# A change to a kernel

A Trainium2 kernel in Tile for eight cores. Each change is traced through the code before it is run; then its result is given, and at the end why.

## The inputs

From the reference program:

~~~python
kernel_name = 'mk_decoder_preln_d1_seqx_r4_de38f0'
~~~

The reference program's inputs, by name, type and shape, before any split over the cores:

~~~text
x: bfloat16 [2, 1024, 256]
ctx_768: bfloat16 [2, 64, 192]
L0_attn_Wq: bfloat16 [256, 256]
L0_attn_Wk: bfloat16 [256, 256]
L0_attn_Wv: bfloat16 [256, 256]
L0_attn_Wo: bfloat16 [256, 256]
L0_attn_W_down_kv: bfloat16 [256, 64]
L0_attn_W_up_k: bfloat16 [64, 256]
L0_attn_W_up_v: bfloat16 [64, 256]
L0_xattn_q_w: bfloat16 [256, 256]
L0_xattn_q_b: bfloat16 [256]
L0_xattn_kv_w: bfloat16 [192, 512]
L0_xattn_kv_b: bfloat16 [512]
L0_xattn_proj_w: bfloat16 [256, 256]
L0_xattn_proj_b: bfloat16 [256]
L0_ffn_Wr: bfloat16 [256, 16]
L0_ffn_Wg: bfloat16 [16, 256, 128]
L0_ffn_Wu: bfloat16 [16, 256, 128]
L0_ffn_Wd: bfloat16 [16, 128, 256]
L0_ffn_Sg: bfloat16 [256, 256]
L0_ffn_Su: bfloat16 [256, 256]
L0_ffn_Sd: bfloat16 [256, 256]
~~~

## The kernel

This version passes the check below.

~~~python
import ml_dtypes
import numpy as np
import concourse.bass as bass
from concourse import mybir
from concourse.libnrt import PhysicalAddress, get_dma_mask_from_physical, logical_to_physical_core_id
ACT = mybir.ActivationFunctionType
ALU = mybir.AluOpType
AX = mybir.AxisListType
F32 = mybir.dt.float32
BF = mybir.dt.bfloat16
F16 = mybir.dt.float16
U32 = mybir.dt.uint32
I32 = mybir.dt.int32
L_MIN, L_MAX = 1e-25, 1e32
RATE = 0.01 * 0.01
SHIFT = 30.0
EPS = 1e-5
def input_shard_spec():
    return {"x": ("core_a", None, None), "ctx_768": ("core_a", None, None)}
def _tables():
    j = np.arange(1024, dtype=np.float64)
    f = np.zeros((4, 128, 1160), np.float64)
    for r in range(4):
        up = (j + 256 * r < 1024).astype(np.float64)
        up[:256] = 1.0
        plus = up * np.exp(-RATE * j)
        minus = (1 - up) * np.exp(RATE * (j - 1024))
        cols = np.r_[0:256, 392:1160]
        f[r, :64, cols] = plus[:, None]
        f[r, 64:, cols] = minus[:, None]
        f[r, 64:, 256:384] = np.exp(RATE * j[:128])
        f[r, :, 384:392] = (1.0 / (plus + minus)).reshape(8, 128).T
    i = np.arange(256, dtype=np.float64)
    sg = np.exp(RATE * np.stack([i, -i])) / 16.0
    g = np.repeat(sg, 64, axis=0)
    k = np.arange(128)
    small = np.zeros((128, 154))
    small[:, 0:128] = np.minimum(1.0, np.exp(2 * RATE * (k[:, None] - k[None, :])))
    small[k, 128 + k // 16] = 1
    small[k, 136 + k // 64] = 1
    small[:, 138:154] = np.arange(16)
    sel = np.zeros((128, 4, 2, 64))
    for h in range(8):
        sel[h, h // 2, h % 2, :] = -1
    f32 = lambda a, *s: np.ascontiguousarray(a.reshape(*s), dtype=np.float32)
    return (
        f32(f, 512, 1160),
        f32(g, 128, 256),
        f32(small, 128, 154),
        np.ascontiguousarray(sel.reshape(128, 512)).astype(ml_dtypes.bfloat16),
        np.eye(128, dtype=np.float16),
        np.eye(128).astype(ml_dtypes.bfloat16),
    )
def kernel(tc, ins, outs):
    nc = tc.nc
    out = outs[0]
    V, S, G, T, SP = nc.vector, nc.scalar, nc.gpsimd, nc.tensor, nc.sync
    ftab, gtab, stab, selt, idt, idbt = [
        nc.inline_tensor(a, name=f"tab{n}") for n, a in enumerate(_tables())
    ]
    from contextlib import ExitStack
    with ExitStack() as es:
        cp = es.enter_context(tc.tile_pool(name="const", bufs=1))
        wp = es.enter_context(tc.tile_pool(name="work", bufs=2))
        rt = es.enter_context(tc.tile_pool(name="route", bufs=1))
        fp = es.enter_context(tc.tile_pool(name="ffn", bufs=3))
        pp_ = es.enter_context(tc.tile_pool(name="probs", bufs=10))
        ps_o = es.enter_context(tc.tile_pool(name="ps_o", bufs=1, space=bass.MemoryType.PSUM))
        ps_m = es.enter_context(tc.tile_pool(name="ps_m", bufs=2, space=bass.MemoryType.PSUM))
        es_s = es.enter_context(ExitStack())
        ps_s = es_s.enter_context(tc.tile_pool(name="ps_s", bufs=2, space=bass.MemoryType.PSUM))
        def ctile(shape, dt, name):
            return cp.tile(shape, dt, name=name, tag=name)
        def mps(shape, dt=F32):
            return ps_m.tile(shape, dt, name="mps", tag="mps")
        x = ins["x"]
        pid = SP.partition_id()
        r4 = SP.snap(pid % 4)
        xr = [ctile([128, 2, 256], BF, f"xr{p}") for p in range(4)]
        def load_x(p):
            SP.dma_start(
                out=xr[p][:],
                in_=x[0, bass.ds(((r4 + p) % 4) * 256, 256), :].rearrange("(t p) d -> p t d", p=128),
            )
        def load(eng, shape, src, name, dt=BF):
            t = ctile(shape, dt, name)
            eng.dma_start(out=t[:], in_=src)
            return t
        wupk = ctile([128, 256], BF, "wupk")
        wupv = ctile([128, 256], BF, "wupv")
        fac = ctile([128, 1160], F32, "fac")
        mhalf = ctile([128, 2], F32, "mhalf")
        V.memset(mhalf[:], -0.5)
        ident = load(S, [128, 128], idt[:, :], "ident", F16)
        wk = load(S, [128, 2, 256], ins["L0_attn_Wk"].rearrange("(p j) n -> p j n", j=2), "wk")
        wv = load(S, [128, 2, 256], ins["L0_attn_Wv"].rearrange("(p j) n -> p j n", j=2), "wv")
        load_x(0)
        wd_ = load(G, [128, 2, 64], ins["L0_attn_W_down_kv"].rearrange("(m p) c -> p m c", p=128), "wdn")
        gt = load(G, [128, 256], gtab[:, :], "gt", F32)
        S.dma_start(out=wupk[0:64, :], in_=ins["L0_attn_W_up_k"][:, :])
        wq = load(SP, [128, 2, 256], ins["L0_attn_Wq"].rearrange("(p j) n -> p j n", j=2), "wq")
        small = load(S, [128, 154], stab[:, :], "small", F32)
        wact = ctile([128, 2], F32, "wact")
        S.activation(out=wact[:], in_=mhalf[:], func=ACT.Exp)
        mt, mk, mv_, iota = small[:, 0:128], small[:, 128:136], small[:, 136:138], small[:, 138:154]
        load_x(1)
        load_x(2)
        SP.dma_start(out=fac[:, 0:392], in_=ftab[bass.ds(r4 * 128, 128), 0:392])
        load_x(3)
        SP.dma_start(out=fac[:, 392:1160], in_=ftab[bass.ds(r4 * 128, 128), 392:1160])
        SP.dma_start(out=wupv[0:64, :], in_=ins["L0_attn_W_up_v"][:, :])
        SP.dma_start(out=wupv[64:128, :], in_=ins["L0_attn_W_up_v"][:, :])
        identb = load(SP, [128, 128], idbt[:, :], "identb", BF)
        ctx = load(SP, [64, 192], ins["ctx_768"][0], "ctx")
        kvw = ctile([128, 2, 512], BF, "kvw")
        SP.dma_start(out=kvw[:, 0, :], in_=ins["L0_xattn_kv_w"][0:128, :])
        SP.dma_start(out=kvw[0:64, 1, :], in_=ins["L0_xattn_kv_w"][128:192, :])
        brow = ctile([128, 4, 256], BF, "brow")
        wo = load(SP, [128, 2, 256], ins["L0_attn_Wo"].rearrange("(c p) n -> p c n", p=128), "wo")
        qw = load(SP, [128, 2, 256], ins["L0_xattn_q_w"].rearrange("(p j) n -> p j n", j=2), "qw")
        pw = load(SP, [128, 2, 256], ins["L0_xattn_proj_w"].rearrange("(c p) n -> p c n", p=128), "pw")
        sel = load(SP, [128, 4, 128], selt.rearrange("p (a b) -> p a b", a=4), "sel", BF)
        wr = load(SP, [128, 2, 16], ins["L0_ffn_Wr"].rearrange("(p j) e -> p j e", j=2), "wr")
        sgw = load(SP, [128, 2, 256], ins["L0_ffn_Sg"].rearrange("(p j) n -> p j n", j=2), "sgw")
        suw = load(SP, [128, 2, 256], ins["L0_ffn_Su"].rearrange("(p j) n -> p j n", j=2), "suw")
        sdw = load(SP, [128, 2, 256], ins["L0_ffn_Sd"].rearrange("(c p) n -> p c n", p=128), "sdw")
        wg, wu, wd = [], [], []
        for q in range(4):
            es4 = slice(4 * q, 4 * q + 4)
            wg.append(load(SP, [128, 4, 2, 128], ins["L0_ffn_Wg"][es4].rearrange("e (p j) n -> p e j n", j=2), f"wg{q}"))
            wu.append(load(SP, [128, 4, 2, 128], ins["L0_ffn_Wu"][es4].rearrange("e (p j) n -> p e j n", j=2), f"wu{q}"))
            wd.append(load(SP, [128, 4, 256], ins["L0_ffn_Wd"][es4].rearrange("e f n -> f e n"), f"wd{q}"))
        PEN = mybir.EngineType
        warm = ctile([128, 2], F32, "warm")
        V.memset(warm[:], 1.0)
        G.tensor_tensor(out=warm[:], in0=warm[:], in1=mhalf[:], op=ALU.pow)
        V.memset(wupk[64:128, :], 0.0)
        zer = ctile([128, 512], F16, "zer")
        V.memset(zer[:], 0.0)
        vaug = ctile([128, 8, 16, 17], F16, "vaug")
        V.memset(vaug[:, :, :, 16:17], 1.0)
        def ln_stats(srcs, name):
            n = len(srcs)
            fin = ln_front(srcs, name)
            return fin()
        def ln_front(srcs, name, late=False):
            n = len(srcs)
            st = wp.tile([128, n, 6], F32, name="st" + name, tag="st" + name)
            mv = wp.tile([128, n, 2], F32, name="mvv" + name, tag="mvv" + name)
            ve = wp.tile([128, n], F32, name="ve" + name, tag="ve" + name)
            rs = wp.tile([128, n], F32, name="rs" + name, tag="rs" + name)
            for i in range(n):
                V.bn_stats(out=st[:, i], in_=srcs[i])
            def aggr():
                for i in range(n):
                    V.bn_aggr(out=mv[:, i], in_=st[:, i])
                V.tensor_scalar(out=ve[:], in0=mv[:, :, 1], scalar1=EPS, scalar2=None, op0=ALU.add)
            if not late:
                aggr()
            def fin():
                if late:
                    aggr()
                G.tensor_tensor(out=rs[:], in0=ve[:], in1=mhalf[:, 0:n], op=ALU.pow)
                return [(mv[:, i, 0:1], rs[:, i : i + 1]) for i in range(n)]
            return fin
        def ln_apply(src, mean, rs, name, eng=V):
            xh = wp.tile([128, 256], F16, name="xh" + name, tag="xh" + name)
            eng.tensor_scalar(out=xh[:], in0=src, scalar1=mean, scalar2=rs, op0=ALU.subtract, op1=ALU.mult)
            return xh
        def ln_nb(mean, rs, name):
            nb = wp.tile([128, 1], F32, name="nb" + name, tag="nb" + name)
            V.tensor_scalar(out=nb[:], in0=mean, scalar1=rs, scalar2=-1.0, op0=ALU.mult, op1=ALU.mult)
            return nb
        def ln_apply_act(src, rs, nb, name):
            xh = wp.tile([128, 256], F16, name="xh" + name, tag="xh" + name)
            S.activation(out=xh[:], in_=src, func=ACT.Identity, bias=nb[:], scale=rs)
            return xh
        def ln_T(tp, xh):
            for j in range(2):
                T.transpose(tp[:, j, :], xh[:].rearrange("p (d j) -> p j d", j=2)[:, j, :], ident[:])
        def layernorm_T(src):
            ((mean, rs),) = ln_stats([src], "c")
            xh = ln_apply(src, mean, rs, "c")
            yield
            tp = mps([128, 2, 128], F16)
            ln_T(tp, xh)
            return tp
        xT = [ctile([128, 2, 256], F16, f"xT{p}") for p in range(4)]
        lat = [ctile([128, 256], F16, f"lat{p}") for p in range(4)]
        latb = ctile([128, 128], F16, "latb")
        qT = [ctile([128, 2, 128], F16, f"qT{t}") for t in range(2)]
        qa = [ctile([128, 16, 128], F16, f"qa{t}") for t in range(2)]
        bd = ctile([128, 2, 8, 2, 64], F16, "bd")
        wkvT = ctile([128, 2, 2, 128], F16, "wkvT")
        wkd = ctile([128, 2, 2, 64], F16, "wkd")
        def q_proj(t):
            qp = mps([128, 2, 128])
            for c in range(2):
                for j in range(2):
                    T.matmul(qp[:, c, :], wq[:, j, c * 128 : (c + 1) * 128], xT[0][:, j, t * 128 : (t + 1) * 128], start=(j == 0), stop=(j == 1))
            (V.tensor_copy if t else S.copy)(out=qT[t][:], in_=qp[:])
        def q_absorb(t, g):
            if t == 0 and g < 2:
                qp = ps_o.tile([128, 4, 128], F32, name=f"qp{g}", tag=f"o{g}")
            else:
                qp = mps([128, 4, 128])
            c = g // 2
            for hh in range(4):
                T.matmul(qp[:, hh, :], bd[:, c, 4 * (g % 2) + hh].rearrange("p a c -> p (a c)"), qT[t][:, c, :])
            V.tensor_tensor(out=qa[t][:, 4 * g : 4 * g + 4, :], in0=qp[:], in1=gt[:, t * 128 : (t + 1) * 128].unsqueeze(1).to_broadcast([128, 4, 128]), op=ALU.mult)
        def fcol(p):
            return 0 if p == 0 else 392 + (p - 1) * 256
        def lat_mm(p, cols, dup=False):
            lo, hi = cols
            lp = mps([128, hi - lo])
            for j in range(2):
                T.matmul(lp[:], wkd[:, j].rearrange("p a c -> p (a c)"), xT[p][:, j, lo:hi], start=(j == 0), stop=(j == 1))
            V.tensor_tensor(out=lat[p][:, lo:hi], in0=lp[:], in1=fac[:, fcol(p) + lo : fcol(p) + hi], op=ALU.mult)
            if dup:
                V.tensor_tensor(out=latb[:], in0=lp[:], in1=fac[:, 256:384], op=ALU.mult)
        def v_up(p):
            vp = mps([128, 2, 256])
            for t in range(2):
                T.matmul(vp[:, t, :], lat[p][:, t * 128 : t * 128 + 128], wupv[:])
            V.tensor_tensor(out=vaug[:, 2 * p : 2 * p + 2, :, 0:16], in0=vp[:].rearrange("p t (h d) -> p t h d", d=16), in1=fac[:, 384 + 2 * p : 386 + 2 * p].unsqueeze(2).unsqueeze(3).to_broadcast([128, 2, 16, 16]), op=ALU.mult)
        def dummy(n, rhs=None):
            rhs = zer[:] if rhs is None else rhs
            wt = ps_o.tile([128, 512], F32, name="wt", tag="o1")
            for _ in range(n):
                T.matmul(wt[:, 0 : rhs.shape[-1]], zer[:, 0:128], rhs)
        fins = {}
        def prologue():
            dummy(5)
            tp = ps_s.tile([128, 2, 512], F32, name="s", tag="s")[:, 0].rearrange("p (m j d) -> p m j d", m=2, j=2)
            for m in range(2):
                for j in range(2):
                    T.matmul(tp[:, m, j, :], wk[:, j, m * 128 : (m + 1) * 128], ident[:], start=True, stop=False)
                    T.matmul(tp[:, m, j, :], wv[:, j, m * 128 : (m + 1) * 128], ident[:], start=False, stop=True)
            S.copy(out=wkvT[:], in_=tp)
            upT = mps([128, 2, 64])
            for c in range(2):
                T.matmul(upT[:, c, :], wupk[:, c * 128 : (c + 1) * 128], ident[:, 0:64])
            def mkbd(c):
                V.tensor_tensor(out=bd[:, c, :, 0, :], in0=upT[:, c, :].unsqueeze(1).to_broadcast([128, 8, 64]), in1=mk.unsqueeze(2).to_broadcast([128, 8, 64]), op=ALU.mult)
            def dupbd(c):
                V.tensor_copy(out=bd[:, c, :, 1, :], in_=bd[:, c, :, 0, :])
            dummy(1)
            wps = ps_s.tile([128, 2, 512], F32, name="s", tag="s")[:, 0, 0:128].rearrange("p (j c) -> p j c", j=2)
            for j in range(2):
                for m in range(2):
                    T.matmul(wps[:, j, :], wkvT[:, m, j, :], wd_[:, m, :], start=(m == 0), stop=(m == 1))
            S.copy(out=wkd[:], in_=wps.unsqueeze(2).to_broadcast([128, 2, 2, 64]))
            (s0,) = ln_stats([xr[0][:, 0, :]], "a0")
            (s1,) = ln_stats([xr[0][:, 1, :]], "a1")
            mkbd(0)
            xh0 = ln_apply(xr[0][:, 0, :], *s0, "a0")
            tp0 = mps([128, 2, 128], F16)
            ln_T(tp0, xh0)
            S.copy(out=xT[0][:, :, 0:128], in_=tp0[:])
            xh1 = ln_apply(xr[0][:, 1, :], *s1, "a1")
            tp1 = mps([128, 2, 128], F16)
            ln_T(tp1, xh1)
            dummy(2, xh1[:])
            dupbd(0)
            fin1 = ln_front([xr[1][:, 0, :], xr[1][:, 1, :]], "b1")
            b0, b1 = fin1()
            V.tensor_copy(out=xT[0][:, :, 128:256], in_=tp1[:])
            q_proj(0)
            mkbd(1)
            nbs = [ln_nb(*b, f"b1{i}") for i, b in enumerate((b0, b1))]
            fins[2] = ln_front([xr[2][:, 0, :], xr[2][:, 1, :]], "b2", late=True)
            xb = [ln_apply_act(xr[1][:, i, :], b[1], nbs[i], f"b1{i}") for i, b in enumerate((b0, b1))]
            q_absorb(0, 0)
            lat_mm(0, (128, 256))
            q_absorb(0, 1)
            tr(1, xb)
            dupbd(1)
        sts, xhs = {}, {}
        def st(p):
            sts[p] = fins[p]() if p in fins else ln_stats([xr[p][:, 0, :], xr[p][:, 1, :]], f"b{p}")
        def xh(p):
            xhs[p] = [ln_apply(xr[p][:, i, :], *sts[p][i], f"b{p}{i}", G if p == 3 else V) for i in range(2)]
        def tr(p, xhs):
            tp = mps([128, 2, 256], F16)
            for i in range(2):
                ln_T(tp[:, :, i * 128 : (i + 1) * 128], xhs[i])
            (S.copy if p == 1 else V.tensor_copy)(out=xT[p][:], in_=tp[:])
        o_ps = {}
        def open_o(t):
            o = ps_o.tile([128, 16, 17], F32, name=f"o{t}", tag=f"o{t}")
            T.matmul(o[:].rearrange("p h d -> p (h d)"), zer[:, 0:128], zer[:, 0:272], start=True, stop=False, skip_group_check=True)
            o_ps[t] = o
        sd = [ctile([128, 16, 128], F32, f"sd{t}") for t in range(2)]
        def keys(t, kt):
            return latb[:] if (t == 1 and kt == 0) else lat[kt // 2][:, (kt % 2) * 128 : (kt % 2) * 128 + 128]
        def diag(t, g):
            ds = mps([128, 4, 128]) if t == 0 else ps_o.tile([128, 4, 128], F32, name="ds", tag="o0")
            T.matmul(ds[:].rearrange("p h q -> p (h q)"), keys(t, t), qa[t][:, 4 * g : 4 * g + 4, :].rearrange("p h q -> p (h q)"))
            V.tensor_tensor(out=sd[t][:, 4 * g : 4 * g + 4, :], in0=ds[:], in1=mt.unsqueeze(1).to_broadcast([128, 4, 128]), op=ALU.mult)
        def attn_p(t, kt, half):
            if kt == t:
                src = sd[t][:, 8 * half : 8 * half + 8, :].rearrange("p h q -> p (h q)")
            else:
                s = ps_s.tile([128, 2, 512], F32, name="s", tag="s")
                for gi in range(2):
                    g = 2 * half + gi
                    T.matmul(s[:, gi, :], keys(t, kt), qa[t][:, 4 * g : 4 * g + 4, :].rearrange("p h q -> p (h q)"))
                src = s[:].rearrange("p a n -> p (a n)")
            pr = pp_.tile([128, 8, 128], BF, name="pr", tag="pr")
            S.activation(out=pr[:].rearrange("p h q -> p (h q)"), in_=src, func=ACT.Exp, bias=-SHIFT)
            return pr
        def attn_o(t, kt, half, pr, last):
            for hh in range(8):
                h = half * 8 + hh
                pv_last[0] = T.matmul(o_ps[t][:, h, :], pr[:, hh, :], vaug[:, kt, h, :], start=False, stop=last, skip_group_check=True)
        def attn(t, kt, last):
            for half in range(2):
                attn_o(t, kt, half, attn_p(t, kt, half), last)
        rla = ctile([128, 2, 16], F32, "rla")
        nrm_last, pv_last, marks = [None], [None], []
        def normalise(o, t, name):
            rl = rla[:, t] if name == "a" else wp.tile([128, 16], F32, name="rl", tag="rl")[:]
            V.reciprocal(out=rl, in_=o[:, :, 16])
            on = wp.tile([128, 256], F16, name="on", tag="on")
            V.tensor_tensor(out=on[:].rearrange("p (h d) -> p h d", d=16), in0=o[:, :, 0:16], in1=rl.unsqueeze(2).to_broadcast([128, 16, 16]), op=ALU.mult)
            yield on
            tp = mps([128, 2, 128], F16)
            for c in range(2):
                nrm_last[0] = T.transpose(tp[:, c, :], on[:, c * 128 : (c + 1) * 128], ident[:])
            oT = wp.tile([128, 2, 128], F16, name="oT", tag="oT")
            V.tensor_copy(out=oT[:], in_=tp[:])
            yield
            return oT
        kbd = ctile([128, 2, 512], F16, "kbd")
        vbd = ctile([128, 8, 34], F16, "vbd")
        brow_ld = [(0, ins["L0_xattn_kv_b"][0:256]), (1, ins["L0_xattn_kv_b"][256:512]), (2, ins["L0_xattn_proj_b"][:])]
        mph = [[ctile([128, 128], BF, f"mph{t}{g}") for g in range(2)] for t in range(2)]
        ones = ctile([128, 128], F16, "ones")
        ident4 = ctile([128, 128], F16, "ident4")
        cT = ctile([128, 2, 2, 64], BF, "cT")
        qbb = ctile([128, 2], BF, "qbb")
        qb4 = ctile([128, 2], F32, "qb4")
        qwc = ctile([128, 2, 256], F16, "qwc")
        pwc = ctile([128, 3, 257], F16, "pwc")
        def more_consts():
            G.memset(kvw[64:128, 1, :], 0.0)
            G.memset(brow[:], 0.0)
            for i, src in brow_ld:
                SP.dma_start(out=brow[0:1, i, :], in_=src.unsqueeze(0))
            for g in range(2):
                SP.dma_start(out=qbb[:, g : g + 1], in_=ins["L0_xattn_q_b"][g * 128 : (g + 1) * 128].unsqueeze(1))
            G.memset(ones[:], 1.0)
            G.memset(cT[:], 0.0)
            G.tensor_scalar(out=ident4[:], in0=ident[:], scalar1=0.25, scalar2=None, op0=ALU.mult)
            for t in range(2):
                for g in range(2):
                    G.memset(mph[t][g][:], 0.0)
            for c in range(3):
                centre_pw(c)
        def centre_pw(c):
            src = brow[:, 2, :] if c == 2 else pw[:, c, :]
            pm = wp.tile([128, 256], F32, name="pm", tag="qs")
            w = 128
            G.tensor_tensor(out=pm[:, 0:128], in0=src[:, 0:128], in1=src[:, 128:256], op=ALU.add)
            while w > 1:
                w //= 2
                G.tensor_tensor(out=pm[:, 0:w], in0=pm[:, 0:w], in1=pm[:, w : 2 * w], op=ALU.add)
            G.tensor_scalar(out=pm[:, 0:1], in0=pm[:, 0:1], scalar1=1.0 / 256, scalar2=None, op0=ALU.mult)
            G.tensor_copy(out=pwc[:, c, 256:257], in_=pm[:, 0:1])
            G.tensor_scalar(out=pwc[:, c, 0:256], in0=src, scalar1=pm[:, 0:1], scalar2=None, op0=ALU.subtract)
        def cross_prep():
            ctp = mps([128, 2, 64], BF)
            T.transpose(ctp[:, 0, :], ctx[:, 0:128], identb[0:64, 0:64])
            T.transpose(ctp[0:64, 1, :], ctx[:, 128:192], identb[0:64, 0:64])
            V.tensor_copy(out=cT[:, 0, :, :], in_=ctp[:, 0, :].unsqueeze(1).to_broadcast([128, 2, 64]))
            V.tensor_copy(out=cT[0:64, 1, :, :], in_=ctp[0:64, 1, :].unsqueeze(1).to_broadcast([64, 2, 64]))
            for gg in range(2):
                kp = mps([128, 64])
                for c in range(2):
                    T.matmul(kp[:], kvw[:, c, gg * 128 : (gg + 1) * 128], cT[:, c, 0, :], start=(c == 0), stop=False)
                T.matmul(kp[:], brow[:, 0, gg * 128 : (gg + 1) * 128], ones[:, 0:64], start=False, stop=True)
                V.tensor_tensor(out=kbd[:, gg].rearrange("p (h k) -> p h k", k=64), in0=kp[:].unsqueeze(1).to_broadcast([128, 8, 64]), in1=mk.unsqueeze(2).to_broadcast([128, 8, 64]), op=ALU.mult)
            wm = mps([128, 256])
            for j in range(2):
                T.matmul(wm[:], ones[:], qw[:, j, :], start=(j == 0), stop=(j == 1))
            for j in range(2):
                V.scalar_tensor_tensor(out=qwc[:, j, :], in0=wm[:], scalar=-1.0 / 256, in1=qw[:, j, :], op0=ALU.mult, op1=ALU.add)
            vp = mps([128, 256])
            for c in range(2):
                T.matmul(vp[:], cT[:, c].rearrange("p a k -> p (a k)"), kvw[:, c, 256:512], start=(c == 0), stop=False)
            T.matmul(vp[:], ones[:], brow[:, 1, :], start=False, stop=True)
            v5 = vbd[:].rearrange("p a (b d) -> p a b d", d=17)
            for b in range(2):
                V.tensor_scalar(out=v5[:, :, b, 0:16], in0=vp[:].rearrange("p (a b d) -> p a b d", b=2, d=16)[:, :, b, :], scalar1=mv_[:, b : b + 1], scalar2=None, op0=ALU.mult)
                V.tensor_copy(out=v5[:, :, b, 16:17], in_=mv_[:, b : b + 1].unsqueeze(1).to_broadcast([128, 8, 1]))
            V.tensor_scalar(out=qb4[:], in0=qbb[:], scalar1=0.25, scalar2=None, op0=ALU.mult)
            yield
        ve4, hr, r2 = [[ctile([128, 1], F32, f"{n}{t}") for t in range(2)] for n in ("ve4", "hr", "r2")]
        x2c = [ctile([128, 256], F16, f"x2_{t}") for t in range(2)]
        m2, hh = [[ctile([128, 1], F32, f"{n}{t}") for t in range(2)] for n in ("m2", "hh")]
        xT3 = [ctile([128, 2, 128], F16, f"xT3_{t}") for t in range(2)]
        cw = [ctile([128, 16], F32, f"cw{t}") for t in range(2)]
        def chain(t, ps_x=None):
            nrm = normalise(o_ps[t], t, "a")
            on = next(nrm)
            yield
            if t:
                wt = ps_o.tile([128, 512], F32, name="wt", tag="o1")
            def keep(rhs, n=2):
                for _ in range(n if t else 0):
                    T.matmul(wt[:], rhs[:, 0:128], zer[:])
            oT = yield from nrm
            marks.append(nrm_last[0])
            keep(on[:])
            ap = mps([128, 256])
            for c in range(2):
                apm = T.matmul(ap[:], oT[:, c, :], wo[:, c, :], start=(c == 0), stop=(c == 1))
            marks.append(apm)
            x1 = wp.tile([128, 256], F16, name="x1", tag="x1")
            V.tensor_tensor(out=x1[:], in0=ap[:], in1=xr[0][:, t, :], op=ALU.add)
            tp = mps([128, 2, 128], F16)
            ln_T(tp, x1)
            keep(x1[:], 3)
            x1T = wp.tile([128, 2, 128], F16, name="x1T", tag="x1T")
            S.copy(out=x1T[:], in_=tp[:]) if t else V.tensor_copy(out=x1T[:], in_=tp[:])
            st_ = wp.tile([128, 6], F32, name="st1", tag="st1")
            mv1 = wp.tile([128, 2], F32, name="mv1", tag="mv1")
            rs16 = wp.tile([128, 1], F16, name="rs16", tag="rs16")
            V.bn_stats(out=st_[:], in_=x1[:])
            V.bn_aggr(out=mv1[:], in_=st_[:])
            ve1 = wp.tile([128, 1], F32, name="ve1", tag="ve1")
            x1c = wp.tile([128, 256], F16, name="x1c", tag="x1c")
            V.tensor_scalar(out=ve1[:], in0=mv1[:, 1:2], scalar1=EPS, scalar2=None, op0=ALU.add)
            G.tensor_tensor(out=rs16[:], in0=ve1[:], in1=mhalf[:, 0:1], op=ALU.pow)
            yield
            def snt(gg):
                if not t:
                    return mps([128, 8, 64])
                return ps_x.tile([128, 8, 64], F32, name="x", tag="x") if gg else ps_o.tile([128, 8, 64], F32, name="sn", tag="o1")
            sns = []
            qp = mps([128, 2, 128])
            for gg in range(2):
                for j in range(2):
                    T.matmul(qp[:, gg, :], qwc[:, j, gg * 128 : (gg + 1) * 128], x1T[:, j, :], start=(j == 0), stop=(j == 1))
            qs = wp.tile([128, 2, 128], F32, name="qs", tag="qs")
            S.copy(out=qs[:], in_=qp[:]) if t else V.tensor_copy(out=qs[:], in_=qp[:])
            rb = mps([128, 128])
            T.matmul(rb[:], rs16[:].to_broadcast([128, 128]), ident4[:])
            keep(x1T[:].rearrange("p a q -> p (a q)"), 3)
            q2 = wp.tile([128, 2, 128], F16, name="q2", tag="q2")
            V.tensor_tensor(out=qs[:], in0=qs[:], in1=rb[:].unsqueeze(1).to_broadcast([128, 2, 128]), op=ALU.mult)
            for gg in range(2):
                V.tensor_scalar(out=q2[:, gg, :], in0=qs[:, gg, :], scalar1=qb4[:, gg : gg + 1], scalar2=None, op0=ALU.add)
            yield
            for gg in range(2):
                sns.append(snt(gg))
                T.matmul(sns[gg][:].rearrange("p h k -> p (h k)"), q2[:, gg, :], kbd[:, gg, :])
            def stm(gg):
                st = ps_o.tile([128, 4, 128], F32, name="st", tag="o1") if t and gg else mps([128, 4, 128])
                T.matmul(st[:].rearrange("p a q -> p (a q)"), zer[:, 0:128], zer[:], start=True, stop=False, skip_group_check=True)
                for a in range(4):
                    T.matmul(st[:, a, :], kbd[:, gg, a * 128 : (a + 1) * 128], q2[:, gg, :], start=False, stop=False, skip_group_check=True)
                return st
            sts_ = [stm(0)] if t else []
            for gg in range(2):
                V.tensor_reduce(out=mph[t][gg][:, 0:8], in_=sns[gg][:], axis=AX.X, op=ALU.max)
            if t:
                sts_.append(stm(1))
            V.tensor_scalar(out=x1c[:], in0=x1[:], scalar1=mv1[:, 0:1], scalar2=None, op0=ALU.subtract)
            p2 = wp.tile([128, 8, 128], BF, name="p2", tag="p2")
            for gg in range(2):
                mtp = mps([128, 128], BF)
                T.transpose(mtp[:], mph[t][gg][:], identb[:])
                mT = wp.tile([128, 128], BF, name="mT", tag="mT")
                S.copy(out=mT[:], in_=mtp[:]) if t else V.tensor_copy(out=mT[:], in_=mtp[:])
                st = sts_[gg] if t else stm(gg)
                for a in range(4):
                    T.matmul(st[:, a, :], sel[:, a, :], mT[:], start=False, stop=True, skip_group_check=True)
                S.activation(out=p2[:, gg * 4 : gg * 4 + 4, :], in_=st[:], func=ACT.Exp)
                yield
            if t:
                S.activation(out=wact[:], in_=p2[:, 7, 0:2], func=ACT.Silu)
            o2 = mps([128, 16, 17])
            for a in range(8):
                T.matmul(o2[:, 2 * a : 2 * a + 2, :].rearrange("p h d -> p (h d)"), p2[:, a, :], vbd[:, a, :])
            oT2 = yield from normalise(o2, t, "b")
            pp = mps([128, 257])
            T.matmul(pp[:], ones[:], pwc[:, 2, :], start=True, stop=False)
            for c in range(2):
                T.matmul(pp[:], oT2[:, c, :], pwc[:, c, :], start=False, stop=(c == 1))
            V.tensor_tensor(out=x2c[t][:], in0=pp[:, 0:256], in1=x1c[:], op=ALU.add)
            yield "x2c"
            tp = mps([128, 2, 128], F16)
            ln_T(tp, x2c[t])
            V.tensor_copy(out=xT3[t][:], in_=tp[:])
            sq = wp.tile([128, 256], F16, name="sq", tag="sq")
            va = wp.tile([128, 1], F32, name="va", tag="va")
            V.scalar_tensor_tensor(out=sq[:], in0=x2c[t][:], scalar=1.0 / 256, in1=x2c[t][:], op0=ALU.mult, op1=ALU.mult, accum_out=va[:])
            V.tensor_scalar(out=ve4[t][:], in0=va[:], scalar1=EPS, scalar2=1.0 if t else 4.0, op0=ALU.add, op1=ALU.mult)
            G.tensor_tensor(out=hr[t][:], in0=ve4[t][:], in1=mhalf[:, 0:1], op=ALU.pow)
            V.reciprocal(out=r2[t][:], in_=ve4[t][:])
            V.tensor_tensor(out=m2[t][:], in0=pp[:, 256:257], in1=mv1[:, 0:1], op=ALU.add)
            yield
        def router(t, ps_g):
            rp = mps([128, 16]) if t else ps_o.tile([128, 16], F32, name="rp", tag="o0")
            for j in range(2):
                T.matmul(rp[:], xT3[t][:, j, :], wr[:, j, :], start=(j == 0), stop=(j == 1))
            def rtile(n, name, dt=F32):
                return rt.tile([128, n], dt, name=name, tag=f"{name}{t}")
            m8, i8, i8f, lg, ex = rtile(8, "m8"), rtile(8, "i8", U32), rtile(2, "i8f"), rtile(16, "lg"), rtile(16, "ex")
            s0, s1, sm, rsm = rtile(16, "s0"), rtile(16, "s1"), rtile(1, "sm"), rtile(1, "rsm")
            V.max(out=m8[:], in_=rp[:])
            V.tensor_scalar(out=hh[t][:], in0=hr[t][:], scalar1=0.5 if t else 2.0, scalar2=None, op0=ALU.mult)
            V.tensor_scalar(out=lg[:], in0=rp[:], scalar1=m8[:, 0:1], scalar2=None, op0=ALU.subtract)
            V.max_index(out=i8[:], in_max=m8[:], in_values=rp[:])
            if t:
                th, rd = rtile(16, "thr"), rtile(16, "rdr")
                S.activation(out=th[:], in_=lg[:], func=ACT.Tanh, scale=hh[t][:])
            else:
                S.activation(out=ex[:], in_=lg[:], func=ACT.Exp, scale=hh[t][:], accum_out=sm[:])
            V.tensor_copy(out=i8f[:], in_=i8[:, 0:2])
            V.tensor_scalar(out=s0[:], in0=iota, scalar1=i8f[:, 0:1], scalar2=None, op0=ALU.is_equal)
            V.scalar_tensor_tensor(out=s1[:], in0=iota, scalar=i8f[:, 1:2], in1=s0[:], op0=ALU.is_equal, op1=ALU.add)
            V.tensor_scalar(out=s1[:], in0=s1[:], scalar1=(hr if t else r2)[t][:], scalar2=None, op0=ALU.mult)
            if t:
                V.tensor_scalar(out=rd[:], in0=th[:], scalar1=-1.0, scalar2=1.0, op0=ALU.mult, op1=ALU.add)
                V.reciprocal(out=rd[:], in_=rd[:])
                V.scalar_tensor_tensor(out=ex[:], in0=th[:], scalar=1.0, in1=rd[:], op0=ALU.add, op1=ALU.mult, accum_out=sm[:])
            V.reciprocal(out=rsm[:], in_=sm[:])
            V.scalar_tensor_tensor(out=cw[t][:], in0=ex[:], scalar=rsm[:], in1=s1[:], op0=ALU.mult, op1=ALU.mult)
        ot = [ctile([128, 256], BF, f"ot{t}") for t in range(2)]
        def ffn(t, ps_g, ps_x, redo=False):
            y = ps_o.tile([128, 256], F32, name=f"y{t}", tag=f"o{t}")
            quads = [(None, 2), (0, 4), (4, 4), (8, 4), (12, 2), (14, 2)]
            units = quads if t else [(None, 2)] + [(e, 2) for e in range(0, 16, 2)]
            nu = 0
            h2s, hTs = {}, {}
            def ft(name, n, dt=BF):
                return fp.tile([128, n, 128], dt, name=f"{name}{t}", tag=f"{name}{n}{t}")
            def proj(dst, e0, n, wa, sa):
                for j in range(2):
                    rhs = sa[:, j, :].rearrange("p (e n) -> p e n", n=128) if e0 is None else wa[e0 // 4][:, e0 % 4 : e0 % 4 + n, j, :]
                    T.matmul(dst, xT3[t][:, j, :], rhs, start=(j == 0), stop=(j == 1))
            def front(k):
                if not t and not redo and k in held:
                    with tc.issue_after(held[k].ins):
                        return front_(k)
                front_(k)
            def front_(k):
                e0, n = units[k]
                if n == 2:
                    gu = mps([128, 2, n, 128]) if t and k == 0 else ps_g.tile([128, 2, n, 128], F32, name="gu", tag="gu")
                    gp, up = gu[:, 0], gu[:, 1]
                    proj(gp, e0, n, wg, sgw)
                    proj(up, e0, n, wu, suw)
                else:
                    gp = (ps_g.tile([128, n, 128], F32, name="gu", tag="gu") if k > 2 else mps([128, n, 128]))[:]
                    proj(gp, e0, n, wg, sgw)
                h1, h2 = ft("h1", n), ft("h2", n)
                if t:
                    S.activation(out=h1[:], in_=gp, func=ACT.Silu, scale=hr[t][:])
                else:
                    th = ft("th", n, F16)
                    S.activation(out=th[:], in_=gp, func=ACT.Tanh, scale=hr[t][:])
                    V.scalar_tensor_tensor(out=h1[:], in0=th[:], scalar=1.0, in1=gp, op0=ALU.add, op1=ALU.mult)
                if n > 2:
                    up = mps([128, n, 128])[:]
                    proj(up, e0, n, wu, suw)
                if e0 is None:
                    V.scalar_tensor_tensor(out=h2[:], in0=up, scalar=(hr if t else r2)[t][:], in1=h1[:], op0=ALU.mult, op1=ALU.mult)
                elif t or k % 2:
                    for e in range(n):
                        V.scalar_tensor_tensor(out=h2[:, e], in0=up[:, e], scalar=cw[t][:, e0 + e : e0 + e + 1], in1=h1[:, e], op0=ALU.mult, op1=ALU.mult)
                else:
                    us = ft("hc", n)
                    for e in range(n):
                        S.activation(out=us[:, e], in_=up[:, e], func=ACT.Identity, scale=cw[t][:, e0 + e : e0 + e + 1])
                    V.tensor_tensor(out=h2[:], in0=us[:], in1=h1[:], op=ALU.mult)
                h2s[k] = h2
            def turn(k):
                e0, n = units[k]
                tp = ps_x.tile([128, n, 128], BF, name="x", tag="x")
                for e in range(n):
                    T.transpose(tp[:, e, :], h2s[k][:, e, :], identb[:])
                hTs[k] = ft("hT", n)
                S.copy(out=hTs[k][:], in_=tp[:])
            def down(k):
                nonlocal nu
                e0, n = units[k]
                for e in range(n):
                    rhs = sdw[:, e, :] if e0 is None else wd[e0 // 4][:, e0 % 4 + e, :]
                    T.matmul(y[:], hTs[k][:, e, :], rhs, start=(nu == 0), stop=(nu == 17))
                    nu += 1
            for k in range(len(units) + 2):
                if 0 < k < len(units) - 1:
                    front(k + 1)
                elif k == 0:
                    front(0)
                    front(1)
                if 0 <= k - 1 < len(units):
                    turn(k - 1)
                if k > 1:
                    down(k - 2)
                if k == 0:
                    yield
            if not t:
                V.tensor_scalar(out=x2c[t][:], in0=x2c[t][:], scalar1=m2[t][:], scalar2=None, op0=ALU.add)
            a1, o0, o1 = (m2[t][:], ALU.add, ALU.add) if t else (2.0, ALU.mult, ALU.add)
            if redo:
                yf = wp.tile([128, 256], F32, name="yf", tag="qs")
                V.scalar_tensor_tensor(out=yf[:], in0=y[:], scalar=a1, in1=x2c[t][:], op0=o0, op1=o1)
                G.tensor_copy(out=ot[t][:], in_=yf[:])
            else:
                V.scalar_tensor_tensor(out=ot[t][:], in0=y[:], scalar=a1, in1=x2c[t][:], op0=o0, op1=o1)
        def shift_is_safe():
            cl = ctile([128, 2, 16], F32, "cl")
            ok = ctile([128, 2, 16], F16, "ok")
            okn = ctile([1, 1], I32, "okn")
            V.tensor_scalar(out=cl[:], in0=rla[:], scalar1=1.0 / L_MAX, scalar2=1.0 / L_MIN, op0=ALU.max, op1=ALU.min)
            V.tensor_tensor(out=ok[:], in0=cl[:], in1=rla[:], op=ALU.is_equal)
            cnt = mps([1, 32])
            T.matmul(cnt[:], ones[:, 0:1], ok[:].rearrange("p t h -> p (t h)"))
            okf = ctile([1, 1], F32, "okf")
            V.tensor_reduce(out=okf[:], in_=cnt[:], axis=AX.X, op=ALU.add)
            V.tensor_copy(out=okn[:], in_=okf[:])
            return okn
        def true_max_attention(ps_g, gp):
            gw = gp
            def gtile(shape, dt, name, pool=gp):
                return pool.tile(shape, dt, name=name, tag=name)
            latf = gtile([128, 1024], F32, "latf")
            for p in range(4):
                lp = mps([128, 256])
                for j in range(2):
                    T.matmul(lp[:], wkd[:, j].rearrange("p a c -> p (a c)"), xT[p][:, j, :], start=(j == 0), stop=(j == 1))
                V.tensor_copy(out=latf[:, p * 256 : (p + 1) * 256], in_=lp[:])
            id32 = gtile([128, 128], F32, "id32")
            V.tensor_copy(out=id32[:], in_=ident[:])
            mtt = gtile([128, 128], F32, "mtt")
            mtp = mps([128, 128])
            T.matmul(mtp[:], mt, id32[:])
            V.tensor_copy(out=mtt[:], in_=mtp[:])
            low = gtile([128, 1024], F32, "low")
            V.memset(low[:], -1e4)
            for t in range(2):
                dec = gtile([128, 1024], F32, "dec")
                for kt in range(8):
                    dp = mps([128, 128])
                    c0 = (256 if t else 0) if kt == 0 else 128 if kt == 1 else 392 + (kt - 2) * 128
                    T.matmul(dp[:], gt[:, t * 128 : (t + 1) * 128], fac[:, c0 : c0 + 128])
                    if kt == t:
                        V.scalar_tensor_tensor(out=dec[:, kt * 128 : (kt + 1) * 128], in0=dp[:], scalar=0.25, in1=mtt[:], op0=ALU.mult, op1=ALU.mult)
                    else:
                        V.tensor_scalar(out=dec[:, kt * 128 : (kt + 1) * 128], in0=dp[:], scalar1=0.25, scalar2=None, op0=ALU.mult)
                o = ps_o.tile([128, 16, 17], F32, name=f"og{t}", tag=f"o{t}")
                for h in range(16):
                    qp = mps([128, 128])
                    T.matmul(qp[:], bd[:, h // 8, h % 8].rearrange("p a c -> p (a c)"), qT[t][:, h // 8, :])
                    qf = gtile([128, 128], F32, "qf", gw)
                    V.tensor_copy(out=qf[:], in_=qp[:])
                    sc = gtile([128, 1024], F32, "sc", gw)
                    eq = pp_.tile([128, 1024], BF, name="eq", tag="pr")
                    cl = gtile([128, 1024], F32, "clp", gw)
                    for a in range(2):
                        sp = ps_g.tile([128, 512], F32, name="sp", tag="gu")
                        T.matmul(sp[:], qf[:], latf[:, a * 512 : (a + 1) * 512])
                        V.tensor_scalar(out=sc[:, a * 512 : (a + 1) * 512], in0=sp[:], scalar1=1.0 / 32, scalar2=None, op0=ALU.mult)
                    V.tensor_tensor(out=eq[:], in0=sc[:], in1=sc[:], op=ALU.is_equal)
                    V.tensor_scalar(out=sc[:], in0=sc[:], scalar1=-1e4, scalar2=1e4, op0=ALU.max, op1=ALU.min)
                    V.tensor_copy(out=cl[:], in_=low[:])
                    V.copy_predicated(out=cl[:], mask=eq[:].bitcast(mybir.dt.uint16), data=sc[:])
                    V.tensor_tensor(out=cl[:], in0=cl[:], in1=dec[:], op=ALU.mult)
                    nm = gtile([128, 1], F32, "nmg", gw)
                    V.tensor_reduce(out=nm[:], in_=cl[:], axis=AX.X, op=ALU.max, negate=True)
                    pf = pp_.tile([128, 1024], F16, name="pf", tag="pr")
                    S.activation(out=pf[:], in_=cl[:], func=ACT.Exp, bias=nm[:])
                    pp = ps_g.tile([128, 8, 128], F16, name="pp", tag="gu")
                    for kt in range(8):
                        T.transpose(pp[:, kt, :], pf[:, kt * 128 : (kt + 1) * 128], ident[:])
                    pT = pp_.tile([128, 8, 128], F16, name="pT", tag="pr")
                    V.tensor_copy(out=pT[:], in_=pp[:])
                    for kt in range(8):
                        T.matmul(o[:, h, :], pT[:, kt, :], vaug[:, kt, h, :], start=(kt == 0), stop=(kt == 7))
                o_ps[t] = o
        every = [ctile([128, 8, 256], BF, f"every{t}") for t in range(2)]
        ov = out.rearrange("b (r t p) d -> p t (b r) d", t=2, p=128)
        def send(cc, t):
            recv = cc.sems[t]
            for arm in tc.SwitchCoreId([mybir.EngineType.Pool, mybir.EngineType.SP], n=512):
                me = arm.logical % 8
                if me == 0:
                    cc.wait_entry_barrier(synchronizes=[every[t][:]])
                    inc = 0
                    for r in range(1, 8):
                        ph = logical_to_physical_core_id(arm.logical + r, arm.node_id_4, trn_type="TRN2")
                        inc += bin(get_dma_mask_from_physical(ph, int(arm) % 128)).count("1")
                    cc.wait_inc(recv, inc, acquire=[every[t][:]])
                    SP.dma_start(out=ov[:, t, 1:8, :], in_=every[t][:, 1:8, :])
                else:
                    ph = logical_to_physical_core_id(arm.logical - me, arm.node_id_4, trn_type="TRN2")
                    pa = PhysicalAddress.from_phys(ph, node_id=arm.node_id_4)
                    cc.remote_dma(
                        every[t][:, me, :], ot[t][:], remote_sem=recv, pid=pa.pnc, routing_id=pa.rid,
                        dma_engine_mask=get_dma_mask_from_physical(int(arm) % 128, ph),
                    )
        with tc.collective(replica_groups=[list(range(8))], shared_outs=[e[:] for e in every], sems=2) as cc:
            def run(*gens):
                gens = list(gens)
                while gens:
                    for g in list(gens):
                        if next(g, g) is g:
                            gens.remove(g)
            a_steps = [(1, 0), (2, 0), (3, 0), (1, 1), (2, 1), (3, 1), (4, 0), (5, 0), (4, 1), (5, 1), (6, 0), (0, 0), (7, 0), (6, 1), (0, 1), (7, 1)]
            b_steps = [(0, 0), (2, 0), (3, 0), (4, 0), (5, 0), (6, 0), (0, 1), (2, 1), (3, 1), (4, 1), (5, 1), (6, 1), (7, 0), (7, 1), (1, 0), (1, 1)]
            L = lambda f, *a, **k: (lambda: f(*a, **k))
            hooks = {
                0: [L(st, 2), L(lat_mm, 1, (0, 256)), L(q_absorb, 0, 2)],
                1: [L(open_o, 0), L(xh, 2), L(q_absorb, 0, 3), L(st, 3)],
                2: [lambda: tr(2, xhs[2]), L(xh, 3)],
                3: [L(lat_mm, 2, (0, 256)), L(lat_mm, 0, (0, 128), dup=True)],
                4: [L(v_up, 0), L(q_proj, 1), more_consts],
                5: [lambda: tr(3, xhs[3]), L(v_up, 1)],
                6: [L(lat_mm, 3, (0, 256)), L(open_o, 1)],
                7: [L(diag, 0, 0), L(v_up, 2)],
                8: [L(diag, 0, 1)],
                9: [L(q_absorb, 1, 0), L(v_up, 3)],
                10: [L(diag, 0, 2)],
                11: [L(diag, 0, 3)],
                12: [L(q_absorb, 1, 1)],
                13: [L(q_absorb, 1, 2)],
                14: [L(q_absorb, 1, 3)],
            }
            pend = []
            left = {0: 16, 1: 16}
            def flush():
                t, kt, h, pr = pend.pop(0)
                left[t] -= 1
                attn_o(t, kt, h, pr, left[t] < 2)
            with tc.manual_schedule(engines={PEN.DVE, PEN.Activation, PEN.Pool}):
                prologue()
                for i, (kt, h) in enumerate(a_steps):
                    pend.append((0, kt, h, attn_p(0, kt, h)))
                    for f in hooks.get(i, []):
                        f()
                    if len(pend) > 5:
                        flush()
                while pend:
                    flush()
            for kt, h in b_steps[:3]:
                pend.append((1, kt, h, attn_p(1, kt, h)))
            run(cross_prep())
            c0 = chain(0)
            while next(c0) != "x2c":
                pass
            wt = ps_o.tile([128, 512], F32, name="wt", tag="o0")
            def pace(pr, on):
                if on:
                    T.matmul(wt[:], zer[:, 0:128], pr[:, 0:4, :].rearrange("p h q -> p (h q)"))
            for i, (kt, h) in enumerate(b_steps):
                if i >= 3:
                    pend.append((1, kt, h, attn_p(1, kt, h)))
                if 9 <= i < 13:
                    diag(1, i - 9)
                if i >= 3 and len(pend) > 2:
                    pr = pend[0][3]
                    flush()
                    pace(pr, i == 15)
            while pend:
                pr = pend[0][3]
                flush()
                pace(pr, len(pend) > 0)
            with tc.issue_after(pv_last[0].ins):
                run(c0)
            es_s.close()
            ps_x = es.enter_context(tc.tile_pool(name="ps_x", bufs=1, space=bass.MemoryType.PSUM))
            ps_g = es.enter_context(tc.tile_pool(name="ps_g", bufs=2, space=bass.MemoryType.PSUM))
            ps_b = es.enter_context(tc.tile_pool(name="ps_b", bufs=1, space=bass.MemoryType.PSUM))
            marks.clear()
            run(chain(1, ps_b))
            held = dict(enumerate(marks, 1))
            router(1, ps_g)
            f1 = ffn(1, ps_g, ps_b)
            next(f1)
            okn = shift_is_safe()
            router(0, ps_g)
            run(ffn(0, ps_g, ps_x))
            run(f1)
            n_ok = nc.values_load(okn[:], min_val=0, max_val=4096, skip_runtime_bounds_check_because="a count of 4096 zeros and ones")
            with tc.If(n_ok < 4096):
                with tc.tile_pool(name="guard", bufs=1) as gp:
                    true_max_attention(ps_g, gp)
                for t in range(2):
                    run(chain(t, ps_b))
                    marks.clear()
                    router(t, ps_g)
                    run(ffn(t, ps_g, ps_b if t else ps_x, redo=True))
            S.dma_start(out=ov[:, 0, 0, :], in_=ot[0][:])
            send(cc, 0)
            send(cc, 1)
            G.dma_start(out=ov[:, 1, 0, :], in_=ot[1][:])
~~~

## The check

Each version is built for the chip and then run in the instruction-level simulator with its race detector on. The run must end, and the outputs must be finite and agree with the reference within bounds. A version can fail by a data race, a semaphore race, a deadlock, NaN or inf, wrong values, a read of memory that it has not written, or a refusal by the build. The simulator fills memory that was never written with NaN and refuses most reads of bytes that still belong to an earlier tile. Tile gives a tile its slot at its first write; tiles of one tag take their slots in the order in which the code first writes them, while other ready work may be reordered; a deadlock over slots is found when the kernel is built.

## Change 1, to the kernel above

~~~diff
--- before.py
+++ after.py
@@ -13,7 +13,7 @@
 I32 = mybir.dt.int32
 L_MIN, L_MAX = 1e-25, 1e32
 RATE = 0.01 * 0.01
-SHIFT = 30.0
+SHIFT = 78.0
 EPS = 1e-5
 def input_shard_spec():
     return {"x": ("core_a", None, None), "ctx_768": ("core_a", None, None)}
~~~

### Trace

1. One hunk: `SHIFT = 30.0` becomes `SHIFT = 78.0`. The only use is `bias=-SHIFT` in the Exp of `attn_p`, which writes `pr` (BF, tag "pr"). No shape, bank, tag, semaphore or address changes. Values downstream are `o_ps[t]`, `rla`, `okn` and the condition `n_ok < 4096`.

2. Does the new Exp underflow to an all-zero row? exp(-78) is about 1.3e-34, while the smallest normal float32 and bf16 value is about 1.2e-38. An element becomes subnormal only for a score below about -9.3. A row sum covers 1024 keys, so it reaches zero only if every score of a row is far below that. With LN'ed x and scores spread around zero, a row sum is near 1024 * 1.3e-34 = 1.4e-31, and its reciprocal near 7e30, both finite. The weight scale is not printed, so this is likely rather than certain.

3. Does the PV product lose accuracy? `pr` is bf16, which shares float32's exponent range, and PSUM accumulates in fp32. `vaug` in F16 is unchanged. The common factor exp(-48) cancels between `o[:, :, 0:16]` and `o[:, :, 16]`. `on` in F16 therefore holds ordinary values.

4. What does the guard see? `shift_is_safe` clamps `rla` to [1e-32, 1e25] and compares it with itself. With SHIFT 30, l is near 1024 * 9.4e-14 = 9.6e-11, inside, so 32 columns * 128 ones = 4096 and the branch is skipped. With 78, rla near 7e30 is above 1e25, `ok` is 0 and the count falls below 4096. Rows need a maximum score near 20 to stay safe. The `If` body most likely runs now, so its correctness decides.

5. Is the fallback's score the same function? `latf` is undecayed and duplicated over 128 rows, so `sp` is twice the raw product, and 1/32 gives raw/16. The main path has `gt` with 1/16 and the two halves `plus` and `minus` adding to the decay. `dec`: 64 equal rows per half times 1/16 gives 4 * decay, times 0.25 gives decay. Columns: kt=0 takes 0 for t=0 and 256 for t=1, as `latb` does; kt=1 takes 128; kt=7 takes 392+640=1032 to 1160, the table's end. The diagonal uses `mtt`, the transpose of `mt`, because queries now lie on partitions. It agrees.

6. The softmax: `nm` is the negated maximum, exp(cl+nm) is at most 1 in F16, and each row sum is at least about 1. `eq` in BF is 0x3F80 where a score is not NaN, nonzero as the uint16 mask, so `cl` takes `sc`. `low` is memset before the copy. No NaN arises.

7. PSUM in the fallback: `o` is 16*17*4 = 1088 bytes, one bank. For h=0, kt=0 starts and kt=7 stops; h=1 then starts. The Trainium skill's PSUM page says a start clears bits over the bank, not data; each h is finished before the next opens, so h=0 and h=15 both survive. `pp` is 8*128*2 = 2048 bytes, exactly one bank. `sp` is 512 fp32, also one.

8. Do slots or old values bite on the second pass? og0 and og1 take o0 and o1 after y0 and y1 are read. `chain(0)` reads og0; `rp` and then `y0` follow in o0. `chain(1)` reads og1 in `normalise` before `keep` first writes `wt` in o1. `mph` columns 0:8 are rewritten, the rest stay zero. `x2c`, `m2`, `hr`, `cw` are rewritten by chain and router before ffn reads them. `held` is bypassed by `redo`.

9. Output order: `redo` writes `ot[t]` through `yf`, and the DMAs and `send` come after the `If` in code, with Tile tracking `ot`. The collective calls lie outside the branch, so cores may branch differently without an unequal semaphore count. `rla` is overwritten only after `okn` was loaded.

10. Weighing: the build's structure is unaltered, since the branch was always emitted. The riskiest effect is `rla` near 7e30 sending execution into the `If`, closed by `true_max_attention` recomputing with `nm` and the redo rewriting `ot`. What remains is a fault visible only when the branch executes; none was found. The forecast is a pass, by the slow path.

Verdict before the run: it passes the check (chance of passing: 80 in 100).

### Result

The version passed the check.

## Why change 1 passed

A near version produced NaN or inf:

~~~text
concourse.bass_interp.WorkerFailure: Worker process crashed during simulation: 1 (exit code 1), 2 (exit code 1), 3 (exit code 1), 4 (exit code 1), 5 (exit code 1), 6 (exit code 1), 7 (exit code 1), 8 (exit code 1)
Worker 1 raised bass_rust.NonfiniteError: rla_228 has 32768 nonfinite elements, 100%
(The other workers' errors are in this exception's `raised`, and on stderr.)
~~~

From that version to this one:

~~~diff
--- before.py
+++ after.py
@@ -14,5 +14,5 @@
 L_MIN, L_MAX = 1e-25, 1e32
 RATE = 0.01 * 0.01
-SHIFT = 150.0
+SHIFT = 78.0
 EPS = 1e-5
 def input_shard_spec():
~~~

The place most at risk is `V.reciprocal(out=rl, in_=o[:, :, 16])` in `normalise`, whose `rl` is `rla[:, t]`. It runs before the guard can act, so a zero or too small row sum becomes inf there. What keeps it finite is `SHIFT = 78.0` in `bias=-SHIFT`: exp(-78) is about 1.3e-34, so a typical sum stays representable and its reciprocal finite.

If that value leaves `shift_is_safe`'s band of 1e-32 to 1e25, `tc.If(n_ok < 4096)` selects `true_max_attention`, which subtracts the true row maximum through `bias=nm[:]`. Whether the branch ran is not shown; likely it did. Both paths compute the same softmax, because the constant factor cancels.

The near version's only differing line is `SHIFT = 150.0`. exp(-150) is about 7e-66, below float32 unless the score is large, so sums vanish. The message, `rla_228 has 32768 nonfinite elements, 100%`, names exactly that reciprocal's output. The count 32768 is 128 * 16 * 16, the size of the broadcast view of `rl` that the multiply into `on` reads, so the check most likely stops at that read, the line after the reciprocal and before `shift_is_safe` could redirect. The deciding rule comes from code and message: under this check the guard can rescue a finite out-of-band `rla`, while an inf ends the run before the guard is reached, although its clamp and compare would count an inf as unsafe too.

On a chip. No chip run of this version is shown, and a pass in the simulator leaves that open.

The trace in hindsight. The forecast was right. Step 2 decided it: the reciprocal stays finite, and step 4 sends out-of-band rows to the fallback. One false count, in step 4: "Rows need a maximum score near 20 to stay safe". A sum of 1e-25 needs ln = -57.6, so 20.4 holds for a single key; 1024 equal scores add 6.9, and about 13.5 suffices. Steps 2 and 4 rested on a guess at the score scale, since the inputs are not printed. The pass settles that no reciprocal became inf and that the outputs agree; it does not show whether the `If` body executed, so steps 5 to 8 are supported by the code only.

To carry over. When a fixed softmax shift grows, check that the row sum's reciprocal stays finite where it is first written, before any later guard reads it; then check separately that the path the guard selects computes the same function.
